# A change to a kernel

A Trainium2 kernel in raw Bass. Each change is traced through the code before it is run; then its result is given, and at the end why.

## The inputs

From the reference program:

~~~python
kernel_name = 'mk_macaron_d1_jaxref_r8_473f1d'
~~~

The reference program's inputs, by name, type and shape:

~~~text
L0_attn_x: float32 [8, 512, 128]
L0_attn_Wq: float32 [128, 1024]
L0_attn_Wk: float32 [128, 1024]
L0_attn_Wv: float32 [128, 1024]
L0_attn_Wb: float32 [128, 8]
L0_attn_Wa: float32 [128, 8]
L0_attn_Wo: float32 [1024, 128]
L0_attn_ln1_w: float32 [128]
L0_attn_ln1_b: float32 [128]
L0_attn_ln2_w: float32 [128]
L0_attn_ln2_b: float32 [128]
L0_attn_W1: float32 [128, 512]
L0_attn_b1: float32 [512]
L0_attn_W2: float32 [512, 128]
L0_attn_b2: float32 [128]
L0_ffn_w1_w: float32 [512, 128]
L0_ffn_w1_s: float32 [512]
L0_ffn_w2_w: float32 [512, 128]
L0_ffn_w2_s: float32 [512]
L0_ffn_h1_w: float32 [512, 512]
L0_ffn_h1_s: float32 [512]
L0_ffn_h2_w: float32 [512, 512]
L0_ffn_h2_s: float32 [512]
L0_ffn_w3_w: float32 [128, 512]
L0_ffn_w3_s: float32 [128]
~~~

## The kernel

This version passes the check below. Parts that the changes do not touch are left out, as marked.

~~~python
from contextlib import ExitStack
import concourse.bass as bass
from concourse import mybir
B, T, D, H, HID = 8, 512, 128, 8, 512
C = 128
NC = T // C
U = NC * H
KB = HID // 128
BS = 32
NBLK = C // BS
EPS_LN, EPS_L2 = 1e-5, 1e-6
NEG = -1e30
RSQRT_STEPS = 11
# ... lines 14 to 19 stand in the diff
JOINS = 4
COPIES_DVE, COPIES_ACT = (0, 2, 6, 8, 10), (0, 2, 4, 6, 8)
# ... lines 22 to 36 left out
    return 6 * NC * b + (keys if g == 0 else max(keys, queries)) + 1
def span(chunks):
# ... lines 39 to 44 stand in the diff
    return (b, c) == (B - 1, NC - 1)
def build_program(nc, d):
# ... lines 47 to 49 left out
    with ctx:
        def sb(name, shape, dt=f32):
            return ctx.enter_context(nc.sbuf_tensor(name, shape, dt))
        def sem(name):
            return ctx.enter_context(nc.semaphore(name))
# ... lines 55 to 68 left out
        b2row = sb("b2row", [128, D])
        ident = sb("ident", [128, 128])
# ... lines 71 to 76 stand in the diff
        x2 = sb("x2", [128, NC, D])
        n0 = sb("n0", [128, NC, D])
# ... lines 79 to 82 left out
        grow = rows_or_g[:, :].rearrange("p (h n) -> p h n", h=H)
# ... lines 84 to 93 left out
        V = sb("V", [128, U, 128])
        KD = sb("KD", [128, U - H, 128])
        KT = sb("KT", [128, U, 128])
        QET = sb("QET", [128, U, 128])
        R = sb("R", [128, U, 128])
        MT = sb("MT", [128, U, 128])
# ... lines 100 to 110 stand in the diff
        blkP = sb("blkP", [128, 256])
        absz = sb("absz", [128, NC * 2 * H])
# ... lines 113 to 119 stand in the diff
        biasj = sb("biasj", [128, U])
        kdl = sb("kdl", [128, U])
        kds = sb("kds", [128, U])
        eg_n = sb("eg_n", [128, U])
        egC_n = sb("egC_n", [128, U])
        egn = sb("egn", [128, U])
        egC = sb("egC", [128, U])
# ... lines 127 to 132 left out
        bank = [ctx.enter_context(nc.psum_tensor(f"bank{i}", [128, 512], f32)) for i in range(8)]
# ... lines 134 to 157 left out
        def logit_bank(b):
            return bank[4] if b == 0 else bank[1]
        blocks_out = nc.dram_tensor("blocks_out", [NBLK, U, BS, BS], f32).ap()
        t_back = nc.dram_tensor("t_back", [NBLK, U, BS, BS], f32).ap()
# ... lines 162 to 166 left out
        ld_x = sem("ld_x")
# ... lines 168 to 171 left out
        c_pool = sem("c_pool")
        st_out = sem("st_out")
# ... lines 174 to 188 left out
        ld_x1 = sem("ld_x1")
# ... lines 190 to 192 left out
        n_g, n_gn, n_gT, n_bias = (sem("n_" + k) for k in ("g", "gn", "gT", "bias"))
# ... lines 194 to 198 left out
        p_norm = sem("p_norm")
# ... lines 200 to 206 stand in the diff
        p_tr, p_trc = sem("p_tr"), sem("p_trc")
# ... lines 208 to 217 left out
        b_TB, b_Rin = sem("b_TB"), sem("b_Rin")
        j_full, j_dve, j_act = sem("j_full"), sem("j_dve"), sem("j_act")
# ... lines 220 to 227 left out
        def units_of(x, n):
            return bank[6 + x][:, :].rearrange("p (u n) -> p u n", u=n)
        block = ctx.enter_context(nc.Block())
        @block.sync
        def _(sp):
            def rows_of(x, b):
                return x[bass.ds(b, 1), :, :].rearrange("o (c p) n -> p (o c) n", p=128)
# ... lines 235 to 245 stand in the diff
            for dst, src in ((h1[:, :, :], d["h1T"].rearrange("(k p) n -> p k n", p=128)),
# ... lines 247 to 250 left out
                sp.dma_start(dst, src).then_inc(ld_h, 16)
            load_x1(0)
            for dst, src in ((wba[:, 0:H], d["Wb"]), (wba[:, H:], d["Wa"]),
# ... lines 254 to 257 left out
                sp.dma_start(dst, src).then_inc(ld_a, 16)
# ... lines 259 to 265 left out
            def blocks(b, c):
                sp.wait_ge(p_dk, b * 2 * NC + 2 * c + 2)
                for p in range(NBLK):
                    r = slice(BS * p, BS * p + BS)
                    sp.dma_start(blocks_out[p, H * c:H * c + H, :, :].rearrange("u j i -> j u i"),
                                 R[r, H * c:H * c + H, r]).then_inc(b_out, 16)
# ... lines 272 to 279 left out
            def k_store(b, c):
                sp.wait_ge(k_turned, (b - 1) * NC + c + 1)
                sp.dma_start(k_rows[c, :, :], R[:, H * c:H * c + H, :].rearrange("p h n -> p (h n)")).then_inc(k_out, 16)
# ... lines 283 to 339 left out
            def back(b):
                sp.wait_ge(b_prod, b * 2 * (BS - 1) + 2 * (BS - 1))
                sp.dma_start(t_back.rearrange("p u i c -> (p u) (i c)"), blkT[:, :]).then_inc(b_Tout, 16)
# ... lines 343 to 368 stand in the diff
            e_store(0), load_xin(2), load_x1(1), P_alone(), e_load(0, 1), back0(), scaled_rows(0), rows(1), grow_in(1, 0)
            for t in range(1, B - 2):
                P(t), load_x1(t + 1), load_xin(t + 2), back(t), scaled_rows(t), rows(t + 1), store(t - 1), grow_in(t + 1, 0)
            P(B - 2), load_x1(B - 1), back(B - 2), scaled_rows(B - 2), rows(B - 1), store(B - 3), grow_in(B - 1, 0)
# ... lines 373 to 379 stand in the diff
            pool.memset(triu[:, :], 1.0)
            pool.memset(maskf[:, :], 0.0).then_inc(c_mem, 1)
            pool.memset(ones[:, :], 1.0)
# ... lines 383 to 388 left out
            pool.affine_select(out=maskf[:, :], in_=maskf[:, :], compare_op=ALU.is_ge, fill=NEG,
                               base=0, pattern=[[1, 128]], channel_multiplier=-1).then_inc(c_pool, 1)
# ... lines 391 to 401 left out
            def P_alone():
# ... lines 403 to 406 left out
                pool.wait_ge(b_turn, 3)
                for c in range(1, NC):
                    scaled_q(0, c)
            def norm(b, g):
                heads_of = slice(H if g == NC else 0, H if g == 0 else 2 * H)
                pool.wait_ge(p_ssq, (b - 1) * NG + g + 1)
                pool.tensor_tensor(rnorm[:, heads_of], ssq[:, heads_of],
                                   mhalf[:, :].to_broadcast([128, heads_of.stop - heads_of.start]), ALU.pow
                                   ).then_inc(p_norm, 1)
            def mask(s, b, c):
# ... lines 417 to 423 stand in the diff
                pool.wait_ge(p_unit, b * NC + c + 1)
# ... lines 425 to 427 left out
                pool.tensor_tensor(KD[:, u, :], krow[c],
                                   kds[:, u].unsqueeze(2).to_broadcast([128, H, 128]), ALU.mult).then_inc(p_kd, 1)
# ... lines 430 to 437 left out
            def invert(b):
# ... lines 439 to 441 left out
                for j in range(BS - 1):
# ... lines 443 to 446 left out
                    pool.tensor_tensor(prod, A3[:, j, j + 1:].unsqueeze(2).to_broadcast([128, n, m]),
                                       T3[:, j:j + 1, 0:m].to_broadcast([128, n, m]), ALU.mult).then_inc(b_prod, 1)
                    pool.wait_ge(b_prod, b * steps + 2 * j + 1)
                    pool.tensor_tensor(T3[:, j + 1:, 0:m], T3[:, j + 1:, 0:m], prod, ALU.subtract).then_inc(b_prod, 1)
# ... lines 451 to 453 left out
                pool.tensor_tensor(A3, T3.rearrange("q i c -> q c i"),
                                   ones[:, :].unsqueeze(2).to_broadcast([128, BS, BS]), ALU.mult).then_inc(b_R, 1)
            def M_residual(b, n, chunks=WHOLE):
# ... lines 457 to 459 left out
                pool.tensor_tensor(x1m[:, k, :], xa[:, k, :], x1m[:, k, :], ALU.add).then_inc(m_xab, 1)
            def M_bias(n, chunks=WHOLE):
                k = span(chunks)
                pool.wait_ge(m_xab, n + 1)
                pool.tensor_tensor(x1m[:, k, :], x1m[:, k, :],
                                   b2row[:, :].unsqueeze(1).to_broadcast([128, len(chunks), D]), ALU.add).then_inc(m_xab2, 1)
            def SP(s, p):
# ... lines 467 to 481 left out
                if p is not None:
                    invert(p)
# ... lines 484 to 489 stand in the diff
                SP(t - 1, t)
            SP(B - 2, B - 1), SP(B - 1, None)
        @block.vector
        def _(dve):
            def rsqrt(done, b, x, y, ta, tb):
# ... lines 495 to 497 left out
                dve.tensor_scalar(y.bitcast(i32), ta.bitcast(i32), -1, 0x5F3759DF, ALU.mult, ALU.add).then_inc(done, 1)
                for i in range(3):
                    dve.wait_ge(done, n + 3 * i + 2)
                    dve.tensor_tensor(ta, y, y, ALU.mult).then_inc(done, 1)
# ... lines 502 to 507 left out
            def moments(s, b, x, eps=EPS_LN, chunks=WHOLE):
# ... lines 509 to 515 left out
                dve.tensor_tensor(s.tb[:, k], s.st[:, k, 2], s.st[:, k, 5], ALU.add).then_inc(s.aggr, 1)
# ... lines 517 to 519 left out
                dve.scalar_tensor_tensor(out=s.ta[:, k], in0=s.ta[:, k], scalar=0.25, in1=s.ta[:, k],
                                         op0=ALU.mult, op1=ALU.mult).then_inc(s.sq, 1)
                dve.wait_ge(s.sq, b + 1)
                dve.tensor_tensor(s.ve[:, k], s.ve[:, k], s.ta[:, k], ALU.add).then_inc(s.var, 1)
            def normed(s, b, x, out, chunks=WHOLE):
                dve.wait_ge(s.newton, b * RSQRT_STEPS + RSQRT_STEPS)
                for c in chunks:
                    last = dve.tensor_scalar(out[:, c, :], x[:, c, :], s.mean[:, c:c + 1], s.rs[:, c:c + 1],
                                             ALU.subtract, ALU.mult)
                last.then_inc(s.rows, 1)
            def inverse(s, b, chunks=WHOLE):
                k = span(chunks)
                dve.wait_ge(s.var, b + 1)
# ... lines 533 to 540 stand in the diff
                layernorm(ln_f["f2"], n, x2, xn, chunks)
            def LN_M_moments(b, n, chunks=WHOLE):
# ... lines 543 to 549 left out
            def gating(n, b, o, chunks=WHOLE):
# ... lines 551 to 553 left out
                dve.scalar_tensor_tensor(out=gated(n, b)[:, o, k], in0=bank[gate_bank(n, b, o) + 1][:, k], scalar=s2[:, o:o + 1],
                                         in1=gate_out(n, b, o)[:, k], op0=ALU.mult, op1=ALU.mult).then_inc(f["hid"], 1)
            def result(n, b, x, chunks=WHOLE):
                f, k = F[n], span(chunks)
                dve.wait_ge(f["l4"], b + 1)
                dve.tensor_tensor(xn[:, k, :], heads(bank[4])[:, k, :], s3row[:, :].unsqueeze(1).to_broadcast([128, len(chunks), D]),
                                  ALU.mult).then_inc(f["sc"], 1)
# ... lines 561 to 567 stand in the diff
            def N_rows(b, out, first, done):
                s = ln_n
                dve.wait_ge(s.newton, b * RSQRT_STEPS + RSQRT_STEPS)
                for c in range(NC):
                    last = dve.tensor_scalar(out[:, c, :], x1[:, c, :], s.mean[:, c:c + 1], s.rs2[:, first + c:first + c + 1],
                                             ALU.subtract, ALU.mult)
# ... lines 574 to 578 left out
            def N_moments(b):
# ... lines 580 to 584 left out
                dve.tensor_scalar(s.v2[:, NC:], s.ve[:, :], 1.0 + EPS_LN, EPS_LN * EPS_LN, ALU.mult, ALU.add).then_inc(n_v2, 1)
            def gates_abs(b):
                dve.wait_ge(n_logit, b + 1)
                z = logit_bank(b)[:, 0:NC * 2 * H]
                dve.tensor_scalar(lz[:, :], z, -1.0, None, ALU.mult).then_inc(n_abs, 1)
                dve.wait_ge(n_abs, b * 2 + 1)
                dve.tensor_tensor(absz[:, :], z, lz[:, :], ALU.max).then_inc(n_abs, 1)
            def gates_log(b):
# ... lines 593 to 601 stand in the diff
                if b > 0:
                    dve.wait_ge(g_out, b * 16)
                dve.tensor_copy(gT[:, :], logit_bank(b)[0:U, 4 * U:4 * U + C]).then_inc(n_gT, 1)
                dve.tensor_copy(gn[:, :], logit_bank(b)[:, 2 * U:4 * U]).then_inc(n_gn, 1)
                dve.wait_ge(n_lg, b + 1)
                dve.tensor_tensor(biasj[:, :], lgb[:, :], logit_bank(b)[:, 2 * U:3 * U], ALU.subtract).then_inc(n_bias, 1)
                dve.wait_ge(n_bias, b + 1)
                dve.tensor_tensor(kdl[:, :], biasj[:, :], gn[:, U:2 * U], ALU.add).then_inc(p_kdl, 1)
            def carry(b):
                dve.wait_ge(p_gexp, b + 1)
                dve.tensor_scalar(egn[:, :], eg_n[:, :], -1.0, None, ALU.mult)
                dve.tensor_copy(egC[:, :], egC_n[:, :]).then_inc(p_carry, 1)
# ... lines 614 to 620 stand in the diff
                dve.wait_ge(b_init, b * 2 + 1)
                dve.memset(blkT[:, 0:BS * BS:BS + 1], 1.0).then_inc(b_init, 1)
            T_ic = blkT[:, :].rearrange("q (i c) -> q i c", i=BS)
            T_ci = blkT[:, :].rearrange("q (i c) -> q c i", i=BS)
# ... lines 625 to 633 stand in the diff
            def squares(b, g):
                lo, hi = H if g == NC else 0, H if g == 0 else 2 * H
# ... lines 636 to 641 left out
                dve.tensor_tensor(bsq[:, lo:hi, :], bst[:, lo:hi, 1::3], bst[:, lo:hi, 1::3], ALU.mult).then_inc(p_ss1, 1)
                dve.wait_ge(p_ss1, k + 1)
                dve.scalar_tensor_tensor(out=bss[:, lo:hi, :], in0=bsq[:, lo:hi, :], scalar=64.0, in1=bst[:, lo:hi, 2::3],
                                         op0=ALU.mult, op1=ALU.add).then_inc(p_ss2, 1)
                dve.wait_ge(p_ss2, k + 1)
                dve.scalar_tensor_tensor(out=ssq[:, lo:hi], in0=bss[:, lo:hi, 0], scalar=EPS_L2, in1=bss[:, lo:hi, 1],
                                         op0=ALU.add, op1=ALU.add).then_inc(p_ssq, 1)
# ... lines 649 to 675 left out
            def norms0(x):
                done = (a_sq, a_sk)[x]
                dve.wait_ge(done, 1)
                dve.tensor_tensor(bsq0, bst0[:, :, 1::3], bst0[:, :, 1::3], ALU.mult).then_inc(done, 1)
                dve.wait_ge(done, 2)
                dve.scalar_tensor_tensor(out=bsq0, in0=bsq0, scalar=64.0, in1=bst0[:, :, 2::3],
                                         op0=ALU.mult, op1=ALU.add).then_inc(done, 1)
                dve.wait_ge(done, 3)
                ssq_x, rnorm_x = (z[:, x, :, :].rearrange("p c h -> p (c h)") for z in (ssq0, rnorm0))
                dve.scalar_tensor_tensor(out=ssq_x, in0=bsq0[:, :, 0], scalar=EPS_L2, in1=bsq0[:, :, 1],
                                         op0=ALU.add, op1=ALU.add).then_inc(done, 1)
# ... lines 687 to 692 left out
            def unit_q0(c):
                dve.wait_ge(a_qnorm, RSQRT_STEPS)
                u = slice(H * c, H * c + H)
                dve.tensor_tensor(V[:, u, :], V[:, u, :], rnorm0[:, 0, c, :].unsqueeze(2).to_broadcast([128, H, 128]), ALU.mult
                                  ).then_inc(a_unit_v, 1)
            def mask0(c):
# ... lines 699 to 705 stand in the diff
                for g in range(2):
                    u = slice(H * c + 4 * g, H * c + 4 * g + 4)
                    dve.wait_ge(p_kk, 2 * c + g + 1)
                    dve.tensor_tensor(R[:, u, :], heads(bank[(4, 6)[g]]), MT[:, u, :], ALU.mult).then_inc(p_dk, 1)
            def decayed_q0(c):
                for g in range(2):
                    u = slice(H * c + 4 * g, H * c + 4 * g + 4)
                    dve.wait_ge(p_kq, 2 * c + g + 1)
                    dve.tensor_tensor(MT[:, u, :], heads(bank[(5, 2)[g]]), MT[:, u, :], ALU.mult).then_inc(p_dq, 1)
            def P_alone():
# ... lines 716 to 720 left out
                for c in range(1, NC):
# ... lines 722 to 731 stand in the diff
                F1_result(1), decayed_q0(0), N_moments(1), decayed_q0(1), N_newton(1), decayed_q0(2), N_rows(1, xn1, NC, ln_n.rows)
                decayed_q0(3)
            def joins_alone():
                turn_T(0), turn_R(0, 1), gates_abs(1), turn_R(0, 3), joined(0, 0)
                turn_R(0, 0), joined(0, 1), gates_log(1)
                turn_R(0, 2), joined(0, 2), cumulated(1), joined(0, 3)
                squares(1, 0), N_rows(1, n0, 0, n_n0)
            def decayed_k(b, c, g):
# ... lines 740 to 742 left out
                dve.tensor_tensor(R[:, u, :], heads(bank[6 + g]), MT[:, u, :], ALU.mult).then_inc(p_dk, 1)
            def decayed_q(b, c, g):
                u = slice(H * c + 4 * g, H * c + 4 * g + 4)
                dve.wait_ge(p_kq, b * 2 * NC + 2 * c + g + 1)
                dve.tensor_tensor(MT[:, u, :], heads(bank[query_bank(b, c, g)]), MT[:, u, :], ALU.mult).then_inc(p_dq, 1)
            def M_result(b, n, chunks=WHOLE):
# ... lines 749 to 755 stand in the diff
            def move(b):
                if b > 0:
                    dve.wait_ge(m_x2, b)
                dve.wait_ge(n_n0, b + 1)
# ... lines 760 to 778 stand in the diff
                    u = H * c + 4 * g + h
                    last = dve.scalar_tensor_tensor(out=V[:, u, :], in0=heads(bank[g])[:, h, :], scalar=egn[:, u:u + 1],
                                                    in1=V[:, u, :], op0=ALU.mult, op1=ALU.add)
                last.then_inc(s_rhs, 1)
            def new_state(b, c, g):
                dve.wait_ge(s_up, b * 6 + 2 * c + g + 1)
                if c == 0:
                    dve.tensor_copy(state[:, 4 * g:4 * g + 4, :], heads(bank[g])).then_inc(s_S, 1)
# ... lines 787 to 793 left out
            def attended(b, c):
# ... lines 795 to 797 left out
                dve.tensor_tensor(xa[:, c, :], bank[2][:, 0:D], xa[:, c, :], ALU.add).then_inc(s_xa, 1)
# ... lines 799 to 835 left out
            def SP_tail(s):
                first, second = PARTS
# ... lines 838 to 846 left out
                M_result(s, s + 1, second), LN_F2(s + 1, second)
                gating("f2", s + 1, 0, second), gating("f2", s + 1, 1, second)
                result("f2", s, x2, first)
                gating("f2", s + 1, 2, second), gating("f2", s + 1, 3, second)
                result("f2", s + 1, x2, second)
            def F1_end(f1):
                p = f1 - 1
# ... lines 854 to 860 stand in the diff
            dve.wait_ge(ld_h, 5 * 16)
            dve.tensor_scalar(s3row[:, :], s3row[:, :], 0.5, None, ALU.mult).then_inc(F["f2"]["sc"], 1)
            dve.wait_ge(F["f2"]["sc"], 1)
            unit_blocks(0), LN_F1(1)
# ... lines 865 to 880 left out
            gates_abs(B - 1), gates_log(B - 1), joined(B - 2, 3), cumulated(B - 1)
            result("f2", B - 3, x2)
# ... lines 883 to 886 left out
                gating("f2", B - 2, o)
# ... lines 888 to 895 stand in the diff
        def _(act):
            def input_T(n, b, chunks=WHOLE):
                k = tokens(chunks)
                act.wait_ge(F[n]["tr"], b + 1)
                act.activation(xT[:, k], bank[0][:, k], ACT.Copy).then_inc(F[n]["xT"], 1)
# ... lines 901 to 910 left out
            def gelus2(n, b, pair, chunks=WHOLE):
                k = tokens(chunks)
                for i in range(2):
                    o = 2 * pair + i
                    act.wait_ge(F[n]["l2"], b * KB + o + 1)
                    act.activation(other[n][:, o, k], bank[layer_bank(n, b, pair) + i][:, k], ACT.Gelu, scale=sh1[:, o:o + 1]
                                   ).then_inc(F[n]["g2"], 1)
            def gelus3(n, b, pair, chunks=WHOLE):
                k = tokens(chunks)
                for i in range(2):
                    o = 2 * pair + i
                    act.wait_ge(F[n]["l3"], b * KB + o + 1)
# ... lines 923 to 940 stand in the diff
            def N_logs(b):
                act.wait_ge(n_abs, b * 2 + 2)
                act.activation(ez[:, :], absz[:, :], ACT.Exp, scale=-1.0).then_inc(n_exp, 1)
                act.wait_ge(n_exp, b + 1)
                act.activation(lz[:, :], ez[:, :], ACT.Ln, bias=1.0).then_inc(n_ln, 1)
            def exps(b):
# ... lines 947 to 952 left out
                act.activation(egC_n[:, :], gn[:, U:2 * U], ACT.Exp).then_inc(p_gexp, 1)
# ... lines 954 to 985 left out
            def silu(b, c, i):
# ... lines 987 to 991 left out
                dst = (QET[:, u, :], krow[c][:, 4 * (i % 2):4 * (i % 2) + 4, :], V[:, u, :])[i // 2]
                act.activation(dst, heads(bank[proj_bank(b, n)]), ACT.Silu).then_inc(p_silu, 1)
            def copy_T(b, c, g):
                u = slice(H * c + 4 * g, H * c + 4 * g + 4)
                act.wait_ge(p_tr, 4 * NC + g + 1)
                act.activation(KT[:, u, :], heads(bank[6 + g]), ACT.Copy).then_inc(p_trc, 1)
            def solved(b, c, g):
                u = slice(H * c + 4 * g, H * c + 4 * g + 4)
                act.wait_ge(s_w, b * 8 + 2 * c + g + 1)
                act.activation(V[:, u, :], heads(bank[g]), ACT.Copy).then_inc(s_wc, 1)
            def output_T(b, c, g):
                act.wait_ge(s_o, b * 8 + 2 * c + g + 1)
                act.activation(oT[:, 4 * g:4 * g + 4, :], heads(bank[2 + g]), ACT.Copy).then_inc(s_oc, 1)
            def M_input(b):
                act.wait_ge(m_tr, b + 1)
                act.activation(xT[:, :], bank[0][:, :], ACT.Identity, scale=ln2w, bias=ln2b).then_inc(m_xT, 1)
# ... lines 1008 to 1011 left out
            def M_input_part(n, chunks):
                k = tokens(chunks)
                act.wait_ge(m_tr, n + 1)
                act.activation(xT[:, k], bank[4 + 2 * (n % 2 == 0)][:, k], ACT.Identity, scale=ln2w, bias=ln2b).then_inc(m_xT, 1)
# ... lines 1016 to 1020 left out
            def SP_tail(s):
                first, second = PARTS
# ... lines 1023 to 1032 left out
            def silus0(c, x):
                for g in range(2):
                    n = place(0, c, 2 * x + g)
                    act.wait_ge(p_proj, n + 1)
                    dst = krow[c][:, 4 * g:4 * g + 4, :] if x == 1 else V[:, H * c + 4 * g:H * c + 4 * g + 4, :]
                    act.activation(dst, heads(bank[lone_bank(n)]), ACT.Silu).then_inc(p_silu, 1)
            def copies0(x, c):
                for g in range(2):
                    act.wait_ge(p_tr, (2 * NC, 0)[x] + 2 * c + g + 1)
                    dst = (KT if x else QET)[:, H * c + 4 * g:H * c + 4 * g + 4, :]
                    act.activation(dst, heads(bank[lone_turn(x, g)]), ACT.Copy).then_inc(p_trc, 1)
# ... lines 1044 to 1119 left out
            act.wait_ge(c_pool, 1)
            act.activation(warm[:, :], ones[:, :], ACT.Silu).then_inc(act_warm, 1)
# ... lines 1122 to 1134 left out
        def _(pe):
# ... lines 1136 to 1221 left out
            def N_logits(b):
                pe.wait_ge(n_nT, b + 1)
                for c in range(NC):
                    last = pe.matmul(logit_bank(b)[:, 16 * c:16 * c + 16], nT[:, 128 * c:128 * c + 128], wba[:, :],
                                     start=True, stop=True)
# ... lines 1227 to 1235 stand in the diff
                    if n >= 4:
                        pe.wait_ge(p_silu, b * 6 * NC + n - 3)
# ... lines 1238 to 1248 left out
            def keys_keys(b, c, g):
# ... lines 1250 to 1255 left out
                else:
                    pe.wait_ge(j_dve, b * ND)
                    pe.wait_ge(j_act, b * NA)
# ... lines 1259 to 1319 left out
            def SP_first(s, p):
# ... lines 1321 to 1327 stand in the diff
                    pe.wait_ge(n_bias, s + 2)
# ... lines 1329 to 1344 left out
            def SP_step(s, p, c, f1):
# ... lines 1346 to 1348 left out
                if c == 2:
                    pe.wait_ge(j_act, s * NA + NA)
                    pe.wait_ge(j_dve, s * ND + ND)
# ... lines 1352 to 1533 left out
            def SP_tail(s):
                first, second = PARTS
                SP_first(s, None), SP_step(s, None, 1, None)
                state_keys(s, 2, 0), state_keys(s, 2, 1)
                pe.wait_ge(j_act, s * NA + NA)
                pe.wait_ge(j_dve, s * ND + ND)
# ... lines 1540 to 1567 left out
                for k in range(FFN_SLOTS):
                    slot("f2", s + 1, k, second)
            def idle_products(bk, n):
                for i in range(n):
                    pe.matmul(bk[:, 0:128], ident[:, :], ident[:, :], start=True, stop=True)
            def hold(bk):
# ... lines 1574 to 1585 stand in the diff
                if k > 0:
                    pe.wait_ge(j_dve, b * ND + COPIES_DVE[k])
                    pe.wait_ge(j_act, b * NA + COPIES_ACT[k])
            def join_quarters(k):
                for i in range(16):
                    col = slice(32 * i, 32 * i + 32)
                    for x in range(2):
                        u = 16 * x + i
                        for e in (0, 64):
                            e, o = slice(e, e + 32), slice(e + 32, e + 64)
                            at = (e, o)[(x + k + 1) % 2]
                            if k == 0:
                                last = pe.matmul(bank[6 + x][at, col], R[e, u, o], TB[e, u, 0:32], start=True, stop=True)
                            else:
                                last = pe.matmul(bank[6 + x][at, col], TB[o, u, 0:32], R[o, u, o], start=True, stop=True)
# ... lines 1601 to 1616 stand in the diff
                else:
# ... lines 1618 to 1622 left out
            pe.wait_ge(c_pool, 1)
# ... lines 1624 to 1645 left out
def kernel(**inputs):
# ... lines 1647 to 1650 left out
    at, ff = "L0_attn_", "L0_ffn_"
# ... lines 1652 to 1670 left out
~~~

## The check

Each version is built for the chip and then run in the instruction-level simulator with its race detector on. The run must end, and the outputs must be finite and agree with the reference within bounds. A version can fail by a data race, a semaphore race, a deadlock, NaN or inf, wrong values, a read of memory that it has not written, or a refusal by the build. The simulator fills memory that was never written with NaN and refuses most reads of bytes that still belong to an earlier tile.

## Change 1, to the kernel above

~~~diff
--- before.py
+++ after.py
@@ -14,6 +14,8 @@
 ALL = range(KB)
 WHOLE = range(NC)
 FFN_SLOTS = 5 * KB
+LOW, HIGH, FIRST, LAST = slice(0, 64), slice(64, 128), slice(0, 2), slice(2, 4)
+ORDER = ((slice(0, 128), slice(0, 128), FIRST), (LOW, HIGH, LAST), (HIGH, LOW, LAST))
 PARTS = (range(0, NC // 2), range(NC // 2, NC))
 JOIN_SLOTS = [6, 9, 12, 16]
 LATE_SLOTS = [11, 13, 16, 18]
@@ -39,6 +41,8 @@
     return slice(chunks[0], chunks[-1] + 1)
 def tokens(chunks):
     return slice(C * chunks[0], C * chunks[-1] + C)
+def swapped(c):
+    return c >= NC // 2
 def turned(b):
     return b in (0, B - 1)
 def at_end(b, c):
@@ -71,6 +75,7 @@
         triu = sb("triu", [128, 128])
         ones = sb("ones", [128, 1])
         maskf = sb("maskf", [128, 128])
+        triu_s, maskf_s = sb("triu_s", [128, 128]), sb("maskf_s", [128, 128])
         xin = sb("xin", [128, NC, D])
         x1 = sb("x1", [128, NC, D])
         x1m = sb("x1m", [128, NC, D])
@@ -100,11 +105,11 @@
         TB = sb("TB", [128, U, 64])
         state = sb("state", [128, H, 128])
         gated1 = TB[:, :, :].rearrange("p (k a) b -> p k (a b)", k=KB)
-        ssq0 = sb("ssq0", [128, 2, NC, H])
-        rnorm0 = sb("rnorm0", [128, 2, NC, H])
-        bst0 = state[:, :, :].rearrange("p h n -> p (h n)")[:, 0:6 * NC * H].rearrange("p (u s) -> p u s", s=6)
-        bsq0 = state[:, :, :].rearrange("p h n -> p (h n)")[:, 256:256 + 2 * NC * H].rearrange("p (u s) -> p u s", s=2)
-        rs_ta, rs_tb = sb("rs_ta", [128, NC * H]), sb("rs_tb", [128, NC * H])
+        room = state[:, :, :].rearrange("p h n -> p (h n)")
+        bst0 = room[:, 0:6 * NC * H].rearrange("p (u s) -> p u s", s=6)
+        bsq0 = room[:, 256:256 + 2 * NC * H].rearrange("p (u s) -> p u s", s=2)
+        ssq0, rnorm0 = (room[:, a:a + 2 * NC * H].rearrange("p (x c h) -> p x c h", x=2, c=NC) for a in (384, 448))
+        rs_ta, rs_tb = room[:, 512:512 + NC * H], room[:, 576:576 + NC * H]
         blkA = sb("blkA", [128, BS * BS])
         oT = blkA[:, :].rearrange("p (h n) -> p h n", h=H)
         blkT = sb("blkT", [128, BS * BS])
@@ -113,7 +118,8 @@
         ez = sb("ez", [128, NC * 2 * H])
         lz = sb("lz", [128, NC * 2 * H])
         lgb = sb("lgb", [128, U])
-        lga = sb("lga", [128, U])
+        lga = sb("lga", [128, 2, U])
+        lga_all = lga[:, :, :].rearrange("p x u -> p (x u)").rearrange("p (a u) -> p a u", a=4)[:, 0::3, :]
         gT = sb("gT", [U, C])
         eT = sb("eT", [U, C])
         gn = sb("gn", [128, 2 * U])
@@ -200,7 +206,8 @@
         a_unit, a_qnorm, a_knorm = sem("a_unit"), sem("a_qnorm"), sem("a_knorm")
         a_sq, a_sk = sem("a_sq"), sem("a_sk")
         a_gate = [sem(f"a_gate{c}") for c in range(NC)]
-        warm, act_warm = sb("warm", [128, 1]), sem("act_warm")
+        warm, act_warm = ez[:, 0:1], sem("act_warm")
+        c_swap = sem("c_swap")
         a_TB, a_unit_v = sem("a_TB"), sem("a_unit_v")
         b_turn, b_T1 = sem("b_turn"), sem("b_T1")
         p_unit, p_kd, p_qe = sem("p_unit"), sem("p_kd"), sem("p_qe")
@@ -235,11 +242,13 @@
             def load_xin(b):
                 if not isinstance(b, int) or b > 0:
                     sp.wait_ge(F["f1"]["tr"], b)
-                sp.dma_start(xin[:, :, :], rows_of(d["x"], b)).then_inc(ld_x, 16)
+                for p, r, k in ORDER:
+                    sp.dma_start(xin[p, k, :], rows_of(d["x"], b)[r, k, :]).then_inc(ld_x, 16)
             def load_x1(b):
                 if not isinstance(b, int) or b > 0:
                     sp.wait_ge(x1_moved, b)
-                sp.dma_start(x1[:, :, :], rows_of(d["x"], b)).then_inc(ld_x1, 16)
+                for p, r, k in ORDER:
+                    sp.dma_start(x1[p, k, :], rows_of(d["x"], b)[r, k, :]).then_inc(ld_x1, 16)
             load_xin(0)
             for dst, src in ((cols[:, :], d["cols"]), (w1[:, :], d["w1T"]), (w2[:, :], d["w2T"])):
                 sp.dma_start(dst, src).then_inc(ld_w, 16)
@@ -343,26 +352,30 @@
                 sp.wait_ge(b_R, b)
                 sp.dma_start(r_back.rearrange("p u c i -> (p u) (c i)"), blkA[:, :]).then_inc(b_Rout, 16)
                 sp.wait_ge(b_Tout, b * 16)
-                for p, col in ((0, 0), (2, 0), (1, BS)):
-                    sp.dma_start(TB[BS * p:BS * p + BS, :, col:col + BS],
-                                 t_back[p, :, :, :].rearrange("u i c -> i u c")).then_inc(b_TB, 16)
+                half = slice(0, U // 2), slice(U // 2, U)
+                for p, col, u in ((0, 0, slice(0, U)), (2, 0, slice(0, U)), (1, BS, half[0]), (3, BS, half[1])):
+                    sp.dma_start(TB[BS * p:BS * p + BS, u, col:col + BS],
+                                 t_back[p, u, :, :].rearrange("u i c -> i u c")).then_inc(b_TB, 16)
                 sp.wait_ge(b_Rout, b * 16)
                 for p in range(NBLK):
                     r = slice(BS * p, BS * p + BS)
                     sp.dma_start(R[r, :, r], r_back[p, :, :, :].rearrange("u c i -> c u i")).then_inc(b_Rin, 16)
             def back0():
-                r = slice(BS, 2 * BS)
                 sp.wait_ge(b_prod, 2 * (BS - 1))
-                sp.dma_start(t_back[1, :, :, :].rearrange("u i c -> u (i c)"), blkT[r, :]).then_inc(b_T1, 16)
-                sp.wait_ge(b_T1, 16)
+                for p in (1, 3):
+                    sp.dma_start(t_back[p, :, :, :].rearrange("u i c -> u (i c)"), blkT[BS * p:BS * p + BS, :]).then_inc(b_T1, 16)
+                sp.wait_ge(b_T1, 2 * 16)
                 sp.wait_ge(a_TB, 1)
-                sp.dma_start(TB[r, :, r], t_back[1, :, :, :].rearrange("u i c -> i u c")).then_inc(b_T1, 16)
+                for p, u in ((1, slice(0, U // 2)), (3, slice(U // 2, U))):
+                    sp.dma_start(TB[BS * p:BS * p + BS, u, BS:2 * BS], t_back[p, u, :, :].rearrange("u i c -> i u c")).then_inc(b_T1, 16)
             def rows(b):
                 sp.wait_ge(n_gT, b + 1)
                 sp.dma_start(g_rows, gT[:, :]).then_inc(g_out, 16)
             def store(b, chunks=WHOLE, n=None):
                 sp.wait_ge(F["f2"]["res"], (b if n is None else n) + 1)
-                sp.dma_start(rows_of(d["out"], b)[:, span(chunks), :], x2[:, span(chunks), :]).then_inc(st_out, 16)
+                for p, r, k in ORDER:
+                    if k.start in chunks:
+                        sp.dma_start(rows_of(d["out"], b)[r, k, :], x2[p, k, :]).then_inc(st_out, 16)
             load_xin(1), rows(0)
             for c in range(NC):
                 gate_rows(MT, c, a_gate[c])
@@ -373,7 +386,7 @@
             P(B - 1), scaled_rows(B - 1), store(B - 2)
             for a in range(2):
                 store(B - 1, PARTS[a], B - 1 + a)
-            sp.wait_ge(st_out, B * 16 + 16)
+            sp.wait_ge(st_out, B * 48)
         @block.gpsimd
         def _(pool):
             pool.memset(ident[:, :], 0.0)
@@ -417,7 +430,7 @@
                 u = slice(H * c, H * c + H)
                 pool.wait_ge(g_in, (b - 1) * 16 * NC + 16 * c + 16)
                 pool.wait_ge(s_o, s * 8 + 2 * c + 2)
-                pool.tensor_tensor(MT[:, u, :], grow, maskf[:, :].unsqueeze(1).to_broadcast([128, H, 128]), ALU.add
+                pool.tensor_tensor(MT[:, u, :], grow, (maskf_s if swapped(c) else maskf)[:, :].unsqueeze(1).to_broadcast([128, H, 128]), ALU.add
                                    ).then_inc(d_mask, 1)
             def scaled_k(s, b, c):
                 u = slice(H * c, H * c + H)
@@ -484,6 +497,7 @@
                     for c in range(1, NC):
                         scaled_q(p, c)
             pool.wait_ge(c_pool, 1)
+            pool.wait_ge(c_swap, 1)
             pool.wait_ge(ld_h, 5 * 16)
             P_alone()
             for t in range(1, B - 1):
@@ -533,8 +547,19 @@
                 rsqrt(s.newton, b, s.ve[:, k], s.rs[:, k], s.ta[:, k], s.tb[:, k])
             def layernorm(s, b, x, out, chunks=WHOLE):
                 moments(s, b, x, EPS_LN, chunks), inverse(s, b, chunks), normed(s, b, x, out, chunks)
+            def swapped_masks():
+                dve.memset(lga[:, :, :], 0.0)
+                dve.memset(triu_s[LOW, HIGH], 0.0)
+                dve.memset(triu_s[HIGH, LOW], 1.0)
+                dve.memset(maskf_s[LOW, HIGH], NEG)
+                dve.memset(maskf_s[HIGH, LOW], 0.0)
+                dve.wait_ge(c_pool, 1)
+                for k in (LOW, HIGH):
+                    dve.tensor_copy(triu_s[k, k], triu[k, k])
+                    last = dve.tensor_copy(maskf_s[k, k], maskf[k, k])
+                last.then_inc(c_swap, 1)
             def LN_F1(b):
-                dve.wait_ge(ld_x, b * 16 + 16)
+                dve.wait_ge(ld_x, b * 48 + 48)
                 layernorm(ln_f["f1"], b, xin, xin)
             def LN_F2(n, chunks=WHOLE):
                 dve.wait_ge(m_x2, n + 1)
@@ -561,7 +586,7 @@
                 dve.wait_ge(f["sc"], b + (2 if n == "f2" else 1))
                 dve.tensor_tensor(x[:, k, :], xn[:, k, :], x[:, k, :], ALU.add).then_inc(f["res"], 1)
             def F1_result(b):
-                dve.wait_ge(ld_x1, b * 16 + 16)
+                dve.wait_ge(ld_x1, b * 48 + 48)
                 result("f1", b, x1)
             def N(b):
                 N_moments(b), N_newton(b), N_rows(b, xn1, NC, ln_n.rows), N_rows(b, n0, 0, n_n0)
@@ -593,9 +618,13 @@
                 dve.wait_ge(n_ln, b + 1)
                 z4 = logit_bank(b)[:, 0:NC * 2 * H].rearrange("p (c s h) -> p c s h", c=NC, s=2)
                 l4 = lz[:, :].rearrange("p (c s h) -> p c s h", c=NC, s=2)
-                for s, dst in ((0, lgb), (1, lga)):
-                    last = dve.scalar_tensor_tensor(out=dst[:, :].rearrange("p (c h) -> p c h", c=NC), in0=z4[:, :, s, :],
-                                                    scalar=0.0, in1=l4[:, :, s, :], op0=ALU.min, op1=ALU.subtract)
+                if b == 0:
+                    dve.wait_ge(c_swap, 1)
+                dve.scalar_tensor_tensor(out=lgb[:, :].rearrange("p (c h) -> p c h", c=NC), in0=z4[:, :, 0, :],
+                                         scalar=0.0, in1=l4[:, :, 0, :], op0=ALU.min, op1=ALU.subtract)
+                last = dve.scalar_tensor_tensor(out=lga_all.rearrange("p a (c h) -> p a c h", c=2),
+                                                in0=z4[:, :, 1, :].rearrange("p (a c) h -> p a c h", a=2), scalar=0.0,
+                                                in1=l4[:, :, 1, :].rearrange("p (a c) h -> p a c h", a=2), op0=ALU.min, op1=ALU.subtract)
                 last.then_inc(n_lg, 1)
             def cumulated(b):
                 dve.wait_ge(n_g, b + 1)
@@ -614,7 +643,7 @@
             def unit_blocks(b):
                 if b == 1:
                     dve.wait_ge(b_turn, 5)
-                    dve.wait_ge(b_T1, 16)
+                    dve.wait_ge(b_T1, 2 * 16)
                 if b > 1:
                     dve.wait_ge(b_Tout, (b - 1) * 16)
                 dve.memset(blkT[:, :], 0.0).then_inc(b_init, 1)
@@ -625,9 +654,9 @@
             def turn_T(b):
                 dve.wait_ge(b_prod, (b + 1) * 2 * (BS - 1))
                 dve.transpose(TB[:, :, 0:BS].rearrange("i u c -> i c u"), T_ci).then_inc(b_turn, 1)
-            def turn_T1(b):
-                r = slice(BS, 2 * BS)
-                dve.transpose(TB[r, :, r].rearrange("i u c -> i c u"), T_ci[r]).then_inc(b_turn, 1)
+            def turn_T1(p):
+                r = slice(BS * p, BS * p + BS)
+                dve.transpose(TB[r, :, BS:2 * BS].rearrange("i u c -> i c u"), T_ci[r]).then_inc(b_turn, 1)
             def turn_R(b, p):
                 r = slice(BS * p, BS * p + BS)
                 dve.transpose(R[r, :, r].rearrange("c u i -> c i u"), T_ic[r]).then_inc(b_turn, 1)
@@ -699,7 +728,9 @@
                 u = slice(H * c, H * c + H)
                 dve.wait_ge(a_gate[c], 16)
                 dve.wait_ge(d_mask, c)
-                dve.tensor_tensor(MT[:, u, :], MT[:, u, :], maskf[:, :].unsqueeze(1).to_broadcast([128, H, 128]), ALU.add
+                if swapped(c):
+                    dve.wait_ge(c_swap, 1)
+                dve.tensor_tensor(MT[:, u, :], MT[:, u, :], (maskf_s if swapped(c) else maskf)[:, :].unsqueeze(1).to_broadcast([128, H, 128]), ALU.add
                                   ).then_inc(d_mask, 1)
             def decayed_k0(c):
                 dve.wait_ge(d_exp, c + 1)
@@ -722,10 +753,11 @@
                     mask0(c), unit_k0(c)
                 for c in range(NC):
                     decayed_k0(c)
-                dve.wait_ge(ld_x, 2 * 16 + 16)
+                dve.wait_ge(ld_x, 2 * 48 + 48)
                 layernorm(ln_f["f1"], 2, xin, xin)
                 dve.wait_ge(F["f1"]["l2"], 2 * KB)
-                dve.memset(TB[0:BS, :, BS:2 * BS], 0.0).then_inc(a_TB, 1)
+                dve.memset(TB[0:BS, 0:U // 2, BS:2 * BS], 0.0)
+                dve.memset(TB[2 * BS:3 * BS, U // 2:U, BS:2 * BS], 0.0).then_inc(a_TB, 1)
                 for c in range(NC):
                     moments0(0, c)
                 norms0(0), unit_q0(0)
@@ -749,7 +781,7 @@
                 k = span(chunks)
                 dve.wait_ge(m_xab2, n + 1)
                 if b > 0:
-                    dve.wait_ge(st_out, b * 16)
+                    dve.wait_ge(st_out, b * 48)
                 dve.wait_ge(m_down, n + 1)
                 bk = M_down_bank(b) if len(chunks) == NC else 7
                 dve.tensor_tensor(x2[:, k, :], heads(bank[bk])[:, k, :], x1m[:, k, :], ALU.add).then_inc(m_x2, 1)
@@ -760,19 +792,21 @@
                 dve.tensor_copy(xa[:, :, :], n0[:, :, :])
                 dve.tensor_copy(x1m[:, :, :], x1[:, :, :]).then_inc(x1_moved, 1)
             def joined(b, k):
+                dve.wait_ge(j_full, b * 2 * JOINS + 2 * k + 2)
                 for x in range(2):
                     half, first = slice(16 * x, 16 * x + 16), slice(16 * x, 16 * x + 8)
-                    at = (slice(0, 32), slice(32, 64))[(x + k + 1) % 2]
-                    dve.wait_ge(j_full, b * 2 * JOINS + 2 * k + (2 if k < 2 else x + 1))
+                    near, far = ((LOW, HIGH), (HIGH, LOW))[x]
                     if k == 0:
+                        at = (slice(32, 64), slice(0, 32))[x]
                         dve.tensor_scalar(TB[32:64, half, 0:32], units_of(x, 16)[at], -1.0, None, ALU.mult).then_inc(j_dve, 1)
                     if k == 1:
+                        at, own_at, own_to = ((slice(0, 32), slice(0, 32), slice(32, 64)), (slice(32, 64), slice(96, 128), slice(96, 128)))[x]
                         dve.tensor_copy(R[0:32, half, 32:64], units_of(x, 16)[at]).then_inc(j_dve, 1)
-                        dve.transpose(TB[32:64, half, 0:32], units_of(x, 16)[at]).then_inc(j_dve, 1)
+                        dve.transpose(TB[own_to, half, 0:32], units_of(x, 16)[own_at]).then_inc(j_dve, 1)
                     if k == 2:
-                        dve.tensor_scalar(TB[64:128, first, :], units_of(x, 8)[64:128], -1.0, None, ALU.mult).then_inc(j_dve, 1)
+                        dve.tensor_scalar(TB[far, first, :], units_of(x, 8)[far], -1.0, None, ALU.mult).then_inc(j_dve, 1)
                     if k == 3:
-                        dve.tensor_copy(R[0:64, first, 64:128], units_of(x, 8)[0:64]).then_inc(j_dve, 1)
+                        dve.tensor_copy(R[near, first, far], units_of(x, 8)[near]).then_inc(j_dve, 1)
             def rhs(b, c, g):
                 dve.wait_ge(s_ks, b * 6 + 2 * (c - 1) + g + 1)
                 for h in range(4):
@@ -854,7 +888,7 @@
                 decayed_q(p, 0, 0), decayed_q(p, 0, 1), decayed_q(p, 1, 0), decayed_q(p, 1, 1)
                 gating("f2", f1 - 2, 0), decayed_q(p, 2, 0), gating("f2", f1 - 2, 1)
                 decayed_q(p, 2, 1), decayed_q(p, 3, 0), decayed_q(p, 3, 1), F1_result(f1)
-            LN_F1(0)
+            swapped_masks(), LN_F1(0)
             dve.wait_ge(ld_w, 3 * 16)
             for o in range(KB):
                 gating("f1", 0, o)
@@ -888,8 +922,8 @@
             for c in range(2, NC):
                 decayed_q(B - 1, c, 0), decayed_q(B - 1, c, 1)
             move(B - 1), carry(B - 1)
-            turn_T(B - 1), turn_R(B - 1, 1), turn_R(B - 1, 3), joined(B - 1, 0), turn_T1(B - 1), joined(B - 1, 1)
-            turn_R(B - 1, 2), joined(B - 1, 2), turn_R(B - 1, 0), joined(B - 1, 3)
+            turn_T(B - 1), turn_R(B - 1, 1), turn_R(B - 1, 3), joined(B - 1, 0), turn_T1(1), turn_T1(3)
+            joined(B - 1, 1), turn_R(B - 1, 2), turn_R(B - 1, 0), joined(B - 1, 2), joined(B - 1, 3)
             result("f2", B - 2, x2)
             SP_tail(B - 1)
         @block.scalar
@@ -923,18 +957,19 @@
                     act.activation(own[n][:, o, k], bank[layer_bank(n, b, 2 + pair) + i][:, k], ACT.Gelu, scale=sh2[:, o:o + 1]
                                    ).then_inc(F[n]["g3"], 1)
             def joined(b, k):
+                act.wait_ge(j_full, b * 2 * JOINS + 2 * k + 2)
                 for x in range(2):
                     half, second = slice(16 * x, 16 * x + 16), slice(16 * x + 8, 16 * x + 16)
+                    near, far = ((LOW, HIGH), (HIGH, LOW))[x]
                     at = (slice(64, 96), slice(96, 128))[(x + k + 1) % 2]
-                    act.wait_ge(j_full, b * 2 * JOINS + 2 * k + (2 if k < 2 else x + 1))
                     if k == 0:
                         act.activation(TB[96:128, half, 0:32], units_of(x, 16)[at], ACT.Copy, scale=-1.0).then_inc(j_act, 1)
                     if k == 1:
                         act.activation(R[64:96, half, 96:128], units_of(x, 16)[at], ACT.Copy).then_inc(j_act, 1)
                     if k == 2:
-                        act.activation(TB[64:128, second, :], units_of(x, 8)[0:64], ACT.Copy, scale=-1.0).then_inc(j_act, 1)
+                        act.activation(TB[far, second, :], units_of(x, 8)[near], ACT.Copy, scale=-1.0).then_inc(j_act, 1)
                     if k == 3:
-                        act.activation(R[0:64, second, 64:128], units_of(x, 8)[64:128], ACT.Copy).then_inc(j_act, 1)
+                        act.activation(R[near, second, far], units_of(x, 8)[far], ACT.Copy).then_inc(j_act, 1)
             def N_T(b):
                 act.wait_ge(n_tr, b + 1)
                 act.activation(nT[:, :], bank[turn_bank(b)][:, :], ACT.Identity, scale=ln1w, bias=ln1b).then_inc(n_nT, 1)
@@ -1227,9 +1262,14 @@
                 last.then_inc(n_logit, 1)
             def N_sums(b):
                 pe.wait_ge(n_lg, b + 1)
-                pe.matmul(logit_bank(b)[:, 2 * U:3 * U], triu[:, :], lga[:, :], start=True, stop=True)
-                pe.matmul(logit_bank(b)[:, 3 * U:4 * U], ones[:, :].to_broadcast([128, 128]), lga[:, :], start=True, stop=True)
-                pe.matmul(logit_bank(b)[0:U, 4 * U:4 * U + C], lga[:, :], triu[:, :], start=True, stop=True).then_inc(n_g, 1)
+                if b == 0:
+                    pe.wait_ge(c_swap, 1)
+                for x in range(2):
+                    u = slice(U // 2 * x, U // 2 * x + U // 2)
+                    pe.matmul(logit_bank(b)[:, 2 * U:3 * U][:, u], (triu, triu_s)[x][:, :], lga[:, x, u], start=True, stop=True)
+                pe.matmul(logit_bank(b)[:, 3 * U:4 * U], ones[:, :].to_broadcast([128, 128]), lga_all, start=True, stop=True)
+                pe.matmul(logit_bank(b)[0:U, 4 * U:4 * U + C], lga[:, 0, :], triu[:, :], start=True, stop=False)
+                pe.matmul(logit_bank(b)[0:U, 4 * U:4 * U + C], lga[:, 1, :], triu_s[:, :], start=False, stop=True).then_inc(n_g, 1)
             def proj(b, c, i):
                 n = place(b, c, i)
                 if b == 1 and n < len(AHEAD):
@@ -1321,7 +1361,7 @@
                 pe.wait_ge(j_dve, s * ND + ND - 1)
                 pe.wait_ge(j_act, s * NA + NA - 1)
                 if turned(s):
-                    pe.wait_ge(b_turn, 11 if s else 5)
+                    pe.wait_ge(b_turn, 12 if s else 5)
                 if p == 1:
                     pe.wait_ge(p_silu, 6 * NC + len(AHEAD))
                 if p is not None:
@@ -1574,12 +1614,12 @@
                 pe.matmul(bk[:, 0:1], ident[:, :], ident[:, 0:1], start=True, stop=True)
             def join_waits(b, k):
                 if turned(b):
-                    pe.wait_ge(b_turn, (1, 3, 4, 5)[k] + (5 if b else 0))
+                    pe.wait_ge(b_turn, (6, 8, 10, 12)[k] if b else (1, 3, 4, 5)[k])
                 if b == 0 and k == 2:
-                    pe.wait_ge(b_T1, 32)
+                    pe.wait_ge(b_T1, 4 * 16)
                 if k == 0:
                     if not turned(b):
-                        pe.wait_ge(b_TB, b * 3 * 16)
+                        pe.wait_ge(b_TB, b * 4 * 16)
                     pe.wait_ge(p_dq, b * 2 * NC + 2 * NC)
                 if k == 1 and not turned(b):
                     pe.wait_ge(b_Rin, b * 4 * 16)
@@ -1601,16 +1641,18 @@
                         if i == 15:
                             last.then_inc(j_full, 1)
             def join_halves(k):
-                for x in range(2):
-                    for i in range(16):
+                for i in range(16):
+                    col = slice(64 * (i // 2), 64 * (i // 2) + 64)
+                    for x in range(2):
                         u = 16 * x + i // 2 + 8 * (i % 2)
-                        col = slice(64 * (i // 2), 64 * (i // 2) + 64)
-                        out = (slice(64, 128), slice(0, 64))[(i + k) % 2]
+                        near, far = ((LOW, HIGH), (HIGH, LOW))[x]
+                        out = (far, near)[(i + k) % 2]
                         if k == 2:
-                            last = pe.matmul(bank[6 + x][out, col], R[0:64, u, 64:128], TB[0:64, u, :], start=True, stop=True)
+                            last = pe.matmul(bank[6 + x][out, col], R[near, u, far], TB[near, u, :], start=True, stop=True)
                         else:
-                            last = pe.matmul(bank[6 + x][out, col], TB[64:128, u, :], R[64:128, u, 64:128], start=True, stop=True)
-                    last.then_inc(j_full, 1)
+                            last = pe.matmul(bank[6 + x][out, col], TB[far, u, :], R[far, u, far], start=True, stop=True)
+                        if i == 15:
+                            last.then_inc(j_full, 1)
             def join(k):
                 if k < 2:
                     join_quarters(k)
~~~

### Trace

1. The hunks in order.
- LOW, HIGH, FIRST, LAST, ORDER and `swapped(c)` are added. They put chunks 2 and 3 in SBUF with token halves exchanged.
- `triu_s` and `maskf_s` are new, 512 bytes per partition each.
- `ssq0`, `rnorm0`, `rs_ta`, `rs_tb` become views of `state`. `lga` doubles, `lga_all` is a view, `warm` becomes a column of `ez`, and `c_swap` is new.
- xin and x1 loads and stores become three DMAs. `back` issues four TB loads, and `back0` handles blocks 1 and 3.
- Pool picks the mask and waits on `c_swap`.
- DVE gains `swapped_masks`, the `gates_log` split, `turn_T1(p)`, two memsets and a new `joined`. ACT's `joined` changes.
- PE: `N_sums`, `join_waits` and `join_halves` change, and `b_turn` goes from 11 to 12.

2. Loads. Each call adds 3*16 = 48. `LN_F1(b)` waits for 48b+48, so 48 for b=0, and `P_alone` waits for 144 for b=2. `load_xin(b)` waits on `F["f1"]["tr"]` >= b, so the next load's increments cannot fill the earlier count. x1 is gated likewise by `x1_moved`. The rows cover k 0:2 on all partitions and k 2:4 by two 64-partition pieces, so no byte of xin is left unwritten.

3. Stores. A whole store has starts 0, 2, 2, all in range(0,4), giving 48. PARTS[0] gives one DMA (16) and PARTS[1] two (32). The total is 7*48+16+32 = 384 = B*48, which is what SP waits for. `M_result` waits b*48, 336 in the tail. Could the tail's first partial store satisfy the second `M_result`? Its `result(..., first)` follows `M_result(s, s + 1, second)` on DVE, so that store comes later.

4. Masks. triu[k,m] is 1 for k<=m. With swapped tokens, LOW rows hold late tokens, so [LOW,HIGH]=0 and [HIGH,LOW]=1, with diagonal halves copied. `maskf` keeps j>=p, so [LOW,HIGH]=NEG and [HIGH,LOW]=0. All match. The copies come after `dve.wait_ge(c_pool, 1)`, and the memsets are on disjoint blocks. `c_swap` is on the last copy of a FIFO engine, and Pool, PE and `mask0` wait for it.

5. `lga`. U=32: flat 64 split into four 16s, and 0::3 takes pieces 0 and 3, which are lga[:,0,0:16] and lga[:,1,16:32]. The other two pieces keep the initial zeros. The `scalar_tensor_tensor` has shape [128,2,2,8] on all operands, three free dimensions, with one PSUM input. At b=0 it waits for `c_swap`, which orders the memset.

6. `N_sums`. Columns 64:80 use triu, 80:96 use triu_s, 96:128 the ones. The gT pair goes to columns 128:256: the first matmul has start=True, clearing bits in the bank for quadrant 0 but not data, then start=False adds. No other start=True lies between them, so the sum holds, and zeros fill the foreign units. The ones matmul takes a [128,2,16] moving operand into a 32-column output. The element counts agree; whether the builder wants equal rank, the Trainium skill does not say. That stays a small risk.

7. Views of `state` (1024 floats). bst0 is 0:192, bsq0 256:320, ssq0 384:448, rnorm0 448:512, rs_ta 512:544, rs_tb 576:608. No two overlap. `new_state` writes `state` on DVE in the SP phase, after `P_alone`'s `unit_q0`. The `rnorm0` uses that are printed are on DVE. Some `P_alone` lines are left out. `warm` in `ez` is written by ACT, and `N_logs` on ACT is later, behind a chain through later ACT results. SBUF grows by about 380 bytes; no total can be formed.

8. TB contents for `join_halves(2)`. For x=0 near is LOW: rows 0:32 need T0|0, rows 32:64 need T10|T1. For x=1 near is HIGH: rows 64:96 need T2|0, rows 96:128 need T32|T3. The zeros come from the two memsets, both after the gated1 wait. Does a join overwrite them? k=2 writes TB[far, first] and TB[far, second]: HIGH for units 0:16, LOW for 16:32, missing both zero blocks. `back` writes column 0 blocks and (1,32,half0), (3,32,half1), also missing them.

9. `back0`. Two stores bring `b_T1` to 32, the wait is 32, then two loads reach 64. PE waits 64 before k=2. `unit_blocks(1)` waits 32, reachable only with both stores complete. `b_TB` gets 64 per batch, and PE waits b*64.

10. `b_turn`. Batch 0 ends at 5. The last batch: turn_T 6, R1 7, R3 8, T1(1) 9, T1(3) 10, R2 11, R0 12. Waits are 6, 8, 10, 12. k=1 needs R1 and R3 (8), k=2 the T1s (10), k=3 the diagonals (12). The DVE turns stand before the `joined` calls that wait on those joins, so there is no cycle. `turn_R(B-1,2)` writes R[64:96,:,64:96] while k=2 may read R[LOW,·,HIGH] and R[HIGH,·,LOW for x=1]; those are disjoint.

11. Places in PSUM. k=1, x=0: PE writes e quadrants, DVE reads 0:32 for both copy and turn, ACT reads 64:96. k=1, x=1: PE writes 32:64 and 96:128. DVE copies from 32:64 and turns from 96:128 into TB[96:128]. The pair is right, since 96:128 holds the e=64 product. k=2, i even: out = far, DVE reads far for first; i odd: near, ACT. k=3: i even near, DVE; i odd far, ACT. Columns are 64*(i//2), units i//2+8*(i%2), in agreement with `units_of(x, 8)`. Counts remain 10 and 8.

12. `join_halves` interleaves x: bank 6 is fed from row half LOW and bank 7 from HIGH at k=2, reversed at k=3. Do two row tiles meet in one bank? No, each bank has one row half per join. Both readers now wait 2k+2, which matches both final increments at i=15.

13. Concurrency at k=1, x=1: the DVE turn reads bank 7, partitions 96:128, and ACT's copy into R[64:96] reads the same quadrant, with no wait between them. The Trainium skill's PSUM page counts read against read as a collision if simultaneous. Both only read, so no bytes race. In order, ACT has this as its second operation and DVE as its fourth, both after the same `j_full` value, so the likely timing puts ACT's read well before. A detector based on data ordering would accept it; one applying the bank rule to reads would not. This is the main hazard.

14. Values. R[far,near] is masked to zero in both orders, R[near,far] gets the k=3 product, and the inverse is taken in token order. The total decay and state sums do not depend on partition order, and `store` undoes the swap.

15. Weighing: counts, masks, zeros and placements all close. The riskiest new access is the DVE turn of bank 7 at 96:128 beside ACT's read. Its data is guarded by `dve.wait_ge(j_full, b * 2 * JOINS + 2 * k + 2)`, and only a read-read bank rule could object. The forecast is a pass, with a PSUM conflict as the main alternative.

Verdict before the run: it passes the check (chance of passing: 66 in 100).

### Result

The version failed with a data race.

~~~text
PsumBankConflict: PSUM bank conflict (core 0): Activation READ(bank7) and the earlier DVE READ(bank7) both use PSUM bank 7, partitions 96-127, and nothing orders them: the earlier instruction is DVE instruction #302 and engine Activation is only synchronized with DVE instructions through #297.
Prior Instruction I-2874 : DVE StreamTranspose out=[dt.float32@TB_set+197632:[[2048, 32], [64, 16], [1, 32]]] in=[dt.float32@bank7_set+49152:[[512, 32], [1, 512]]]  update:S[j_dve]++1
Current Instruction I-6705 : ACT Activation out=[dt.float32@R_set+264288:[[4096, 32], [128, 16], [1, 32]]] in=[dt.float32@bank7_set+49152:[[512, 32], [1, 512]], 0, 1, 0] func=ActivationFunctionType.Copy  update:S[j_act]++1
~~~

## Trying a fix

Step 13 found this fault: DVE instruction #302, the StreamTranspose updating `j_dve`, and the ACT Copy updating `j_act` both read bank 7, partitions 96-127, at k=1, x=1. Activation is synchronized only through DVE #297, so nothing orders the two reads.

~~~diff
--- before.py
+++ after.py
@@ -801,7 +801,7 @@
                         dve.tensor_scalar(TB[32:64, half, 0:32], units_of(x, 16)[at], -1.0, None, ALU.mult).then_inc(j_dve, 1)
                     if k == 1:
-                        at, own_at, own_to = ((slice(0, 32), slice(0, 32), slice(32, 64)), (slice(32, 64), slice(96, 128), slice(96, 128)))[x]
-                        dve.tensor_copy(R[0:32, half, 32:64], units_of(x, 16)[at]).then_inc(j_dve, 1)
-                        dve.transpose(TB[own_to, half, 0:32], units_of(x, 16)[own_at]).then_inc(j_dve, 1)
+                        at, e, o = ((slice(0, 32), slice(0, 32), slice(32, 64)), (slice(96, 128), slice(64, 96), slice(96, 128)))[x]
+                        dve.tensor_copy(R[e, half, o], units_of(x, 16)[at]).then_inc(j_dve, 1)
+                        dve.transpose(TB[o, half, 0:32], units_of(x, 16)[at]).then_inc(j_dve, 1)
                     if k == 2:
                         dve.tensor_scalar(TB[far, first, :], units_of(x, 8)[far], -1.0, None, ALU.mult).then_inc(j_dve, 1)
@@ -966,5 +966,6 @@
                         act.activation(TB[96:128, half, 0:32], units_of(x, 16)[at], ACT.Copy, scale=-1.0).then_inc(j_act, 1)
                     if k == 1:
-                        act.activation(R[64:96, half, 96:128], units_of(x, 16)[at], ACT.Copy).then_inc(j_act, 1)
+                        at, e, o = ((slice(64, 96), slice(64, 96), slice(96, 128)), (slice(32, 64), slice(0, 32), slice(32, 64)))[x]
+                        act.activation(R[e, half, o], units_of(x, 16)[at], ACT.Copy).then_inc(j_act, 1)
                     if k == 2:
                         act.activation(TB[far, second, :], units_of(x, 8)[near], ACT.Copy, scale=-1.0).then_inc(j_act, 1)
~~~

For x=1 the engines exchange copies: DVE alone reads bank 7 at 96:128, ACT alone at 32:64. Every R block is still written once, and the counts stay 10 and 8, with no new wait and so no new cycle. Join 3 waits for both engines' copies. The new risk is a left-out reader or writer of R that waits for only one engine; a second hidden fault in the large change weighs more. Chance of passing: 80 in 100.

The patched version passed the check.

The pass confirms that no bank conflict remains in the simulated run, the patched version not having been run on a chip. At k=1 each engine now reads its own quadrant of bank 7, with no wait added and nothing of the change given up. That no left-out reader or writer of R relied on the old split between the engines rests on the run, since those lines are not printed. A wait at k=1, x=1, for instance DVE's on `j_act` before the transpose, would be another mend, since it would order the two reads.

## Why change 1 failed

The rule that decides the case stands in the Trainium skill's PSUM page: two different engines on one bank and 32-partition quadrant must be ordered, reads against reads included. Before the change DVE read `(slice(0, 32), slice(32, 64))[(x + k + 1) % 2]`, a lower quadrant than any that ACT read in that join. The new `own_at` moves the turn at x=1 to 96:128, which ACT reads there.

A chip would be harmed if the reads overlap in time: the skill page reports `PSUM_COLLISION` and wrong data for such reader pairs. This kernel on a chip was not run.

The trace in hindsight. Step 13 had the exact pair and then discounted it. It cited the rule that read against read collides, yet wrote that "a detector based on data ordering would accept it" and that the likely timing "puts ACT's read well before". Neither clears the pair: the check refused it, and its message names the DVE read as the earlier one. Places within each engine's k=1 work order nothing across engines. The check's list names data races, and the result reports this conflict as one. With the rule already quoted, the unordered pair should have led the forecast.

Step 11 listed the DVE turn's read of 96:128 and closed on the values being right, without setting ACT's quadrant beside it. Step 15 is right that `j_full` guards the data and that only a read-read rule could object, but it wrote that the placements "all close", and they do not: `j_full` orders each reader after PE, not the readers against each other. The recounts of stores (384), `j_dve` (10), `j_act` (8) and `b_turn` (12) hold.

To carry over. When a change moves which partitions of a PSUM bank one engine evacuates, tabulate bank and 32-partition quadrant for every engine that reads or writes that bank. Two engines that access one quadrant of one bank, even if both only read, need an order between them, or else separate quadrants or banks.
